# A change to a kernel

A Trainium2 kernel in raw Bass for eight cores. Each change is traced through the code before it is run; then its result is given, and at the end why.

## The inputs

From the reference program:

~~~python
kernel_name = 'mk_xattn_ffn_d2_seqx_r8_0dd54a'
~~~

The reference program's inputs, by name, type and shape, before any split over the cores:

~~~text
x: float32 [8, 256, 256]
ctx_2048: float32 [8, 64, 256]
L0_xattn_ln_w: float32 [256]
L0_xattn_ln_b: float32 [256]
L0_xattn_wq: float32 [2048, 256]
L0_xattn_wq_scale: float32 []
L0_xattn_q_in_scale: float32 [256]
L0_xattn_wqx: float32 [2048, 256]
L0_xattn_wqx_scale: float32 []
L0_xattn_qx_in_scale: float32 [256]
L0_xattn_wk: float32 [1024, 256]
L0_xattn_wk_scale: float32 []
L0_xattn_k_in_scale: float32 [256]
L0_xattn_wv: float32 [1024, 256]
L0_xattn_wv_scale: float32 []
L0_xattn_v_in_scale: float32 [256]
L0_xattn_w_kv_x: float32 [2048, 256]
L0_xattn_qln_w: float32 [128]
L0_xattn_qln_b: float32 [128]
L0_xattn_kln_w: float32 [128]
L0_xattn_kln_b: float32 [128]
L0_xattn_qxln_w: float32 [128]
L0_xattn_qxln_b: float32 [128]
L0_xattn_kxln_w: float32 [128]
L0_xattn_kxln_b: float32 [128]
L0_xattn_wproj: float32 [256, 4096]
L0_xattn_proj_w_scale: float32 []
L0_xattn_proj_in_scale: float32 []
L0_xattn_proj_smooth: float32 [4096]
L0_ffn_expert_bias: float32 [8]
L0_ffn_gate_w: float32 [8, 256]
L0_ffn_w1: float32 [8, 128, 256]
L0_ffn_w2: float32 [8, 256, 128]
L0_ffn_w3: float32 [8, 128, 256]
L0_ffn_sw1: float32 [128, 256]
L0_ffn_sw2: float32 [256, 128]
L0_ffn_sw3: float32 [128, 256]
L1_xattn_wq: float32 [256, 256]
L1_xattn_bq: float32 [256]
L1_xattn_wkv: float32 [512, 256]
L1_xattn_bkv: float32 [512]
L1_xattn_wp: float32 [256, 256]
L1_xattn_bp: float32 [256]
L1_ffn_select_weight: float32 [8, 256, 8]
L1_ffn_select_mean_diff: float32 [8, 256]
L1_ffn_imp_center: float32 [8]
L1_ffn_imp_slope: float32 [8]
L1_ffn_lora_update: float32 [8, 256, 8]
L1_ffn_lora_degen: float32 [8, 256, 8]
L1_ffn_bias_w: float32 [8, 256]
L1_ffn_debias_w: float32 [8, 256]
~~~

## The kernel

This version passes the check below. Parts that the changes do not touch are left out, as marked.

~~~python
import concourse.bass as bass
from concourse import mybir
from contextlib import ExitStack
import numpy as np
F32 = mybir.dt.float32
F32R = mybir.dt.float32r
BF16 = mybir.dt.bfloat16
F16 = mybir.dt.float16
U16 = mybir.dt.uint16
U32 = mybir.dt.uint32
ALU = mybir.AluOpType
ACT = mybir.ActivationFunctionType
AX = mybir.AxisListType
CORES = 8
B, S, SC, D, HD = 1, 256, 64, 256, 128
G, NH = 8, 16
KT = D // 128
TT = S // 128
NG = G * HD
EPS = 1e-5
FP8_MAX = 448.0
HEAD_SCALE = 1.0 / float(np.sqrt(HD))
Q_IN, QX_IN, K_IN, V_IN = range(4)
# ... lines 24 to 29 left out
        self.engine, self.semaphore, self.count = engine, semaphore, 0
    def tick(self, instruction):
        self.count += 1
        return instruction.then_inc(self.semaphore, 1)
    def settle(self):
        self.engine.wait_ge(self.semaphore, self.count)
# ... lines 36 to 38 left out
def keep_busy(nc, bank, ident, products):
    for _ in range(products):
        nc.tensor.matmul(bank[:, 0:128], ident[:], ident[:], start=True, stop=True)
def spread(column, shape):
    return column.unsqueeze(2).to_broadcast(shape)
class Programs:
# ... lines 45 to 51 stand in the diff
    K_BANKS, CK_BANK, V_BANK, CV_BANKS = ((2, 3), (6, 7)), 4, 5, (5, 4)
    CHUNK = 512
    HALF_G = CHUNK // HD
    w_out = sb("w_out", [128, 2 * NH, D], BF16)
    params = sb("params", [128, PARAMS])
    vin = params[:, 0:KT * 6].rearrange("p (t n) -> p t n", t=KT)
# ... lines 58 to 60 left out
    in_scale = sb("in_scale", [128, 4, KT])
    in_affine = sb("in_affine", [128, 4, KT, 2])
# ... lines 63 to 68 left out
    xs_hi, xs_lo = xs_parts[:, 0], xs_parts[:, 1]
    k_rstd = sb("k_rstd", [128, 2, TT, HALF_G])
    k_shift = sb("k_shift", [128, 2, HALF_G])
    kx_var = sb("kx_var", [2 * SC, HALF_G])
    kx_rstd = sb("kx_rstd", [2 * SC, HALF_G])
    kx_shift = sb("kx_shift", [2 * SC, HALF_G])
    kxT = sb("kxT", [128, HALF_G, 2, SC])
    vx = sb("vx", [2 * SC, NG])
    q_stats = sb("q_stats", [128, TT, 4, 3])
# ... lines 78 to 80 left out
    p = sb("p", [128, 2, TT, S])
# ... lines 82 to 84 left out
    pT = sb("pT", [128, 2, TT, S])
    pxT = sb("pxT", [TT * SC, 2, S])
    y = sb("y", [128, 2, 2 * S], BF16)
    clipped = sb("clipped", [128, 2, 2 * S], F16)
    cat = sb("cat", [128, CAT_SLOTS, 2, S], F16)
    kT, v, qT = (work[:, i * G * S:(i + 1) * G * S] for i in range(3))
    q_work = work[:, 3 * G * S:3 * G * S + 3 * TT * 4 * HD].rearrange("p (a t n) -> p a t n", a=3, t=TT)
    q_raw, q_norm = q_work[:, 0:2], q_work[:, 2]
    kT = kT.rearrange("p (g s) -> p g s", g=G)
# ... lines 94 to 98 left out
    y_in = early_sb("y_in", [128, 4, KT * S], BF16)
    clipped_in = early_sb("clipped_in", [128, 2, KT * S], F16)
    xq = early_sb("xq", [128, 2, KT, S], F16)
    k_stats = early_sb("k_stats", [128, 2, TT, HALF_G, 3])
    k_var = early_sb("k_var", [128, 2, TT, HALF_G])
    k_norm = early_sb("k_norm", [128, TT, NG])
    kx_stats = early_sb("kx_stats", [2 * SC, HALF_G, 3])
    kx_norm = early_sb("kx_norm", [2 * SC, CHUNK])
    ps_q, ps_s = ps[:, 0:2], ps[:, 2:4]
    ps_pxT = ps[:, 4, 0:128]
# ... lines 109 to 115 stand in the diff
    (params_in, ctx_in, w_kx_in, w_vx_in, w_k0_in, w_k1_in, w_v0_in, w_v1_in, w_out_in, x_in, consts_ready,
     scales_ready, exp_warmed, blocks_zeroed) = semaphores(
# ... lines 118 to 132 stand in the diff
     out_done) = semaphores("scores_done top_ready exp_ready p_ready pT_done pT_ready pv_done y_ready cat_ready out_done")
    dve_order, pool_order = semaphores("dve_order pool_order")
    def head(i):
        return 0 <= i < NH
    def scored(step):
        return {-2: 0, -1: -1}.get(step, step + 1)
    def group_at(step, ahead):
        g, odd = divmod(step + ahead, 2)
        return g if not odd and 0 <= g < G else None
    def raws_done(g):
        return TT * g
    def sync(sp):
        sp.dma_start(x[:], P["x"][0].rearrange("(p t) d -> p t d", p=128)).then_inc(x_in, 16)
        sp.dma_start(params[:], P["params"]).then_inc(params_in, 16)
        sp.dma_start(ctxT[:].rearrange("p t a s -> p (t a s)"), P["ctxT"]).then_inc(ctx_in, 16)
        for which, loaded in enumerate((w_kx_in, w_vx_in)):
            for half in range(2):
                sp.dma_start(w_kvx[:, which, half].rearrange("p t n -> p (t n)"), P["w_kvx"][which, half]
                             ).then_inc(loaded, 16)
    def gpsimd(pool, beside):
        pool_ticks = Ticks(pool, pool_order)
        tick, settle = pool_ticks.tick, pool_ticks.settle
        def keys_or_values_in(which, half, loaded):
            nc.gpsimd.dma_start(w_kv[:, which, half].rearrange("p t n -> p (t n)"), P["w_kv"][which, half]
                                ).then_inc(loaded, 16)
        def queries_in(g):
            nc.gpsimd.dma_start(w_q[:, g].rearrange("p t n -> p (t n)"), P["w_q"][g]).then_inc(w_q_in[g], 16)
        def output_in():
            nc.gpsimd.dma_start(w_out[:].rearrange("p c n -> p (c n)"), P["w_out"]).then_inc(w_out_in, 16)
        def power(var, out, var_ready, value, ready):
            pool.wait_ge(var_ready, value)
            rows, columns = out.shape
            nc.gpsimd.tensor_tensor(out, var, minus_half[0:rows, 0:columns], ALU.pow).then_inc(ready, 1)
# ... lines 166 to 172 left out
        def queries_normalised(g):
            pool.wait_ge(q_shift_ready, g + 1)
            wait(pool, qT_done, 2 * g)
            for j in range(4):
                cols = slice(j * HD, (j + 1) * HD)
                last = nc.gpsimd.tensor_scalar(q_norm[:, 0, cols], q_raw[:, g % 2, 0, cols], q_rstd[:, 0, j:j + 1],
                                               q_shift[:, j:j + 1], ALU.mult, ALU.add)
            last.then_inc(q_norm0_ready, 1)
        nc.gpsimd.memset(minus_half[:], -0.5).then_inc(consts_ready, 1)
        tick(nc.gpsimd.memset(ident[:], 0.0))
        keys_or_values_in(0, 0, w_k0_in)
        settle()
        nc.gpsimd.affine_select(out=ident[:], in_=ident[:], compare_op=ALU.not_equal, fill=1.0, base=0,
# ... lines 186 to 189 left out
        power(mv[:, :, 1], rstd[:], x_var_ready, 1, x_rstd_ready)
# ... lines 191 to 198 left out
        power(kx_var[:], kx_rstd[:], kx_var_ready, 1, kx_rstd_ready)
        keys_power(1)
        for g in range(4, G):
            queries_in(g)
        for n in STEPS:
            if (g := group_at(n, 4)) is not None:
                queries_power(g)
            if (g := group_at(n, 4)) is not None:
                queries_normalised(g)
# ... lines 208 to 220 stand in the diff
        def context_normalised():
            act.wait_ge(kx_shift_ready, 1)
            act.wait_ge(kx_rstd_ready, 1)
            for j in range(HALF_G):
                cols = slice(j * HD, (j + 1) * HD)
                last = nc.scalar.activation(kx_norm[:, cols], ps_kx[:, cols], ACT.Identity, scale=kx_rstd[:, j:j + 1],
                                            bias=kx_shift[:, j:j + 1])
            last.then_inc(kx_norm_ready, 1)
        def context_values_out(c):
            act.wait_ge(vx_done, c + 1)
            nc.scalar.activation(vx[:, c * CHUNK:(c + 1) * CHUNK], ps[:, CV_BANKS[c]], ACT.Copy
                                 ).then_inc(vx_ready, 1)
        def keys_normalised(half):
            act.wait_ge(k_shift_ready, half + 1)
            for j in range(HALF_G):
                at = half * CHUNK + j * HD
                last = nc.scalar.activation(k_norm[:, 0, at:at + HD], ps[:, K_BANKS[half][0], j * HD:(j + 1) * HD],
                                            ACT.Identity, scale=k_rstd[:, half, 0, j:j + 1],
                                            bias=k_shift[:, half, j:j + 1])
            last.then_inc(k_norm0_ready, 1)
        def keys_out(half):
            act.wait_ge(kT_done, 2 * half + 1)
            first = half * HALF_G
            nc.scalar.activation(kT[:, first:first + 2].rearrange("p g s -> p (g s)"), ps[:, K_BANKS[half][0]],
                                 ACT.Identity, scale=vec[:, 2:3], bias=vec[:, 3:4]).then_inc(kT0_ready, 1)
        def values_out(half):
            act.wait_ge(v_done, 2 * half + 1)
            nc.scalar.activation(v[:, 0, half * CHUNK:(half + 1) * CHUNK], ps[:, V_BANK], ACT.Copy
                                 ).then_inc(v0_ready, 1)
        def first_queries_normalised():
            act.wait_ge(q_shift_ready, 1)
            for j in range(4):
                cols = slice(j * HD, (j + 1) * HD)
                last = nc.scalar.activation(q_norm[:, 0, cols], ps_q[:, 0, cols], ACT.Identity,
                                            scale=q_rstd[:, 0, j:j + 1], bias=q_shift[:, j:j + 1])
            last.then_inc(q_norm0_ready, 1)
        def first_queries_out():
            act.wait_ge(qT_done, 1)
            nc.scalar.activation(qT[:, 0, 0, :], ps_q[:, 0, :], ACT.Identity, scale=q_affine[:, 0, 0:1],
                                 bias=q_affine[:, 0, 1:2]).then_inc(qT_ready, 1)
        def queries_raw(g):
            for t in range(TT):
                act.wait_ge(q_done, TT * g + t + 1)
                wait(act, (q_norm0_ready, q_norm1_ready)[t], g - 1)
                nc.scalar.activation(q_raw[:, g % 2, t, :], ps_q[:, t, :], ACT.Copy).then_inc(q_raw_ready, 1)
        def queries_out(g):
            for kind in range(2):
                act.wait_ge(qT_done, 2 * g + kind + 1)
                wait(act, scores_done, TT * (2 * g - 2))
                nc.scalar.activation(qT[:, g % 2, kind, :], ps_q[:, kind, :], ACT.Identity,
                                     scale=q_affine[:, kind, 0:1], bias=q_affine[:, kind, 1:2]).then_inc(qT_ready, 1)
        def exponentials(i):
            s = i % 2
            wait(act, pT_done, i - 1)
            for t in range(TT):
                act.wait_ge(top_ready, TT * i + t + 1)
                nc.scalar.activation(p[:, s, t], ps_s[:, t, 0:S], ACT.Exp, bias=top[:, s, t, 0:1],
                                     accum_out=total[:, s, t, 0:1])
                nc.scalar.activation(px[:, s, t], ps_s[:, t, S:S + SC], ACT.Exp, bias=top[:, s, t, 1:2],
# ... lines 280 to 288 left out
        def over_smooth(i):
            act.wait_ge(pv_done, i + 1)
            wait(act, cat_ready, i - 1)
            for part in range(2):
                c = part * NH + i
                last = nc.scalar.activation(y[:, i % 2, part * S:(part + 1) * S], ps_o[i][:, part, :], ACT.Copy,
# ... lines 295 to 297 left out
        nc.scalar.activation(exp_warm[:], minus_half[:, 0:1], ACT.Exp).then_inc(exp_warmed, 1)
        act.wait_ge(affine_ready, 1)
        act.wait_ge(zT_done, 1)
        input_scaled(0)
        input_scaled(1)
        act.wait_ge(scales_ready, 1)
# ... lines 304 to 328 stand in the diff
            if n >= 0 and head(scored(n)):
                exponentials(scored(n))
            if n == 0:
                act.wait_ge(blocks_zeroed, 1)
            if n == NH - 1:
# ... lines 334 to 339 left out
    def vector(dve, beside):
        ticks = Ticks(dve, dve_order)
        tick, settle = ticks.tick, ticks.settle
        def input_parameters():
            for kind in range(4):
                tick(nc.vector.tensor_scalar(inv_in[:, kind, :], vin[:, :, 2 + kind], FP8_SHIFT, None, ALU.mult))
# ... lines 346 to 348 left out
            for i, kind in enumerate(KINDS):
                last = nc.vector.tensor_tensor(in_affine[:, kind], vin[:, :, 0:2],
                                               spread(inv_in[:, kind], [128, KT, 2]), ALU.mult)
            last.then_inc(affine_ready, 1)
        def parameters():
            for kind in range(4):
                tick(nc.vector.tensor_scalar(in_scale[:, kind, :], vin[:, :, 2 + kind], sca[:, kind:kind + 1], FP8_SHIFT,
# ... lines 356 to 360 left out
            for kind in range(2):
                tick(nc.vector.tensor_scalar(q_affine[:, kind, :], vec[:, 4 * kind:4 * kind + 2], HEAD_SCALE, None,
                                             ALU.mult))
            settle()
            nc.vector.tensor_copy(in_scale[:, 0, 0:1], in_scale[:, 0, 0:1]).then_inc(scales_ready, 1)
        def statistics(src):
# ... lines 367 to 372 left out
            nc.vector.tensor_scalar(mv[:, :, 1], mv[:, :, 1], 1.0 + EPS, EPS * EPS, ALU.mult, ALU.add
                                    ).then_inc(x_var_ready, 1)
        def normalised():
            dve.wait_ge(x_rstd_ready, 1)
            for t in range(TT):
                last = nc.vector.tensor_scalar(z[:, t, :], x[:, t, :], mv[:, t, 0:1], rstd[:, t:t + 1],
                                               ALU.subtract, ALU.mult)
            last.then_inc(z_ready, 1)
        def fp8_rounded(values, clipped, out):
            tick(nc.vector.tensor_scalar(clipped, values, FP8_TOP, -FP8_TOP, ALU.min, ALU.max))
# ... lines 383 to 388 stand in the diff
            fp8_rounded(y_in[:, i], clipped_in[:, i % 2], xq[:, i % 2].rearrange("p k s -> p (k s)")
# ... lines 390 to 395 stand in the diff
                    in1=xs_hi[:, KINDS[i], kt, :].bitcast(F32), op0=ALU.mult, op1=ALU.subtract)
            last.then_inc(xs_ready, 1)
        def pair_statistics(stats, src):
            tick(nc.vector.bn_stats(stats.rearrange("p a n -> p (a n)"), src.rearrange("p (a f) -> p f a", a=2)))
# ... lines 400 to 410 stand in the diff
            dve.wait_ge(k_rstd_ready, half + 1)
            nc.vector.scalar_tensor_tensor(out=k_shift[:, half], in0=k_stats[:, half, 0, :, 1], scalar=-1.0,
                                           in1=k_rstd[:, half, 0], op0=ALU.mult, op1=ALU.mult
                                           ).then_inc(k_shift_ready, 1)
        def keys_normalised(half):
            for j in range(HALF_G):
                at = half * CHUNK + j * HD
                last = nc.vector.tensor_scalar(k_norm[:, 1, at:at + HD], ps[:, K_BANKS[half][1], j * HD:(j + 1) * HD],
                                               k_stats[:, half, 1, j, 1:2], k_rstd[:, half, 1, j:j + 1], ALU.subtract,
                                               ALU.mult)
            last.then_inc(k_norm1_ready, 1)
        def keys_out(half):
            dve.wait_ge(kT_done, 2 * half + 2)
            first = half * HALF_G + 2
            nc.vector.tensor_scalar(kT[:, first:first + 2].rearrange("p g s -> p (g s)"), ps[:, K_BANKS[half][1]],
                                    vec[:, 2:3], vec[:, 3:4], ALU.mult, ALU.add).then_inc(kT1_ready, 1)
        def values_out(half):
            dve.wait_ge(v_done, 2 * half + 2)
            nc.vector.tensor_copy(v[:, 1, half * CHUNK:(half + 1) * CHUNK], ps[:, V_BANK]).then_inc(v1_ready, 1)
        def context_statistics():
            dve.wait_ge(kx_done, 1)
            for j in range(0, HALF_G, 2):
                pair_statistics(kx_stats[:, j:j + 2], ps_kx[:, j * HD:(j + 2) * HD])
            variances(kx_var[:], kx_stats[:, :, 2], kx_var_ready)
        def context_shifts():
            dve.wait_ge(kx_rstd_ready, 1)
            nc.vector.scalar_tensor_tensor(out=kx_shift[:], in0=kx_stats[:, :, 1], scalar=-1.0, in1=kx_rstd[:],
                                           op0=ALU.mult, op1=ALU.mult).then_inc(kx_shift_ready, 1)
        def context_keys_out():
# ... lines 440 to 450 stand in the diff
                last = nc.vector.tensor_scalar(q_norm[:, 1, cols], ps_q[:, 1, cols], q_stats[:, 1, j, 1:2],
                                               q_rstd[:, 1, j:j + 1], ALU.subtract, ALU.mult)
            last.then_inc(q_norm1_ready, 1)
        def first_queries_out():
            dve.wait_ge(qT_done, 2)
            nc.vector.tensor_scalar(qT[:, 0, 1, :], ps_q[:, 1, :], q_affine[:, 1, 0:1], q_affine[:, 1, 1:2], ALU.mult,
                                    ALU.add).then_inc(qT_ready, 1)
        def query_statistics(g):
            for t in range(TT):
                dve.wait_ge(q_raw_ready, raws_done(g - 1) + t + 1)
                wait(dve, q_norm1_ready, g)
                for j in range(0, 4, 2):
                    pair_statistics(q_stats[:, t, j:j + 2], q_raw[:, g % 2, t, j * HD:(j + 2) * HD])
        def query_variances():
            variances(q_var[:], q_stats[:, :, :, 2], q_var_ready)
        def query_shifts(g):
            dve.wait_ge(q_rstd_ready, g + 1)
            wait(dve, q_norm0_ready, g)
            nc.vector.scalar_tensor_tensor(out=q_shift[:], in0=q_stats[:, 0, :, 1], scalar=-1.0, in1=q_rstd[:, 0, :],
                                           op0=ALU.mult, op1=ALU.mult).then_inc(q_shift_ready, 1)
        def queries_normalised(g):
            wait(dve, qT_done, 2 * g)
            for j in range(4):
                cols = slice(j * HD, (j + 1) * HD)
                last = nc.vector.tensor_scalar(q_norm[:, 1, cols], q_raw[:, g % 2, 1, cols], q_stats[:, 1, j, 1:2],
                                               q_rstd[:, 1, j:j + 1], ALU.subtract, ALU.mult)
            last.then_inc(q_norm1_ready, 1)
        def tops(i):
            s = i % 2
            for t in range(TT):
                dve.wait_ge(scores_done, TT * i + t + 1)
                nc.vector.tensor_reduce(top[:, s, t, 0:1], ps_s[:, t, 0:S], AX.X, ALU.max, negate=True)
                nc.vector.tensor_reduce(top[:, s, t, 1:2], ps_s[:, t, S:S + SC], AX.X, ALU.max, negate=True
# ... lines 484 to 499 left out
        def result(t):
            dve.wait_ge(out_done, NH)
            nc.vector.scalar_tensor_tensor(out=x1[:, t], in0=ps_out[:, t], scalar=out_scale[:, 0:1], in1=x[:, t],
                                           op0=ALU.mult, op1=ALU.add).then_inc(x1_ready, 1)
        dve.wait_ge(x_in, 16)
        statistics(x)
        dve.wait_ge(params_in, 16)
# ... lines 507 to 546 stand in the diff
                queries_normalised(1)
            if head(n - 2):
                output_rounded(n - 2)
            if (g := group_at(n, 5)) is not None:
                query_statistics(g)
            if n >= 0 and head(scored(n)):
                probabilities(scored(n))
            if (g := group_at(n, 4)) is not None and g != 1:
                query_shifts(g)
                queries_normalised(g)
            beside(n)
        return result
# ... lines 559 to 569 stand in the diff
            rows = slice(t * 128, (t + 1) * 128)
            for kt in range(KT):
                for n, part in enumerate((xs_hi, xs_lo)):
                    last = nc.tensor.matmul(out, part[:, kind, kt, rows], w[:, kt], start=kt + n == 0,
                                            stop=kt + n == KT)
            if done:
                last.then_inc(done, 1)
        def context_keys():
            pe.wait_ge(ctx_in, 16)
            pe.wait_ge(w_kx_in, 32)
            for kt in range(KT):
                for c in range(2):
                    last = nc.tensor.matmul(ps[c * SC:(c + 1) * SC, CK_BANK], ctxT[:, kt, 0],
                                            w_kvx[:, 0, c, kt], start=kt == 0, stop=kt == KT - 1,
                                            skip_group_check=True)
            last.then_inc(kx_done, 1)
        def context_keys_transposed():
            pe.wait_ge(kx_norm_ready, 1)
            for j in range(HALF_G):
                last = nc.tensor.transpose(ps[:, CK_BANK, j * 2 * SC:(j + 1) * 2 * SC],
                                           kx_norm[:, j * HD:(j + 1) * HD], ident[:])
            last.then_inc(kxT_done, 1)
        def context_values(c):
            pe.wait_ge((v1_ready, kxT_ready)[c], (2, 1)[c])
            pe.wait_ge(w_vx_in, 32)
            for kt in range(KT):
                last = nc.tensor.matmul(ps[:, CV_BANKS[c]], ctxT[:, kt].rearrange("p a s -> p (a s)"),
                                        w_kvx[:, 1, c, kt], start=kt == 0, stop=kt == KT - 1)
            last.then_inc(vx_done, 1)
        def keys(half):
            pe.wait_ge((w_k0_in, w_k1_in)[half], 16)
            pe.wait_ge(xs_ready, KINDS.index(K_IN) + 1)
            for t in range(TT):
                linear(ps[:, K_BANKS[half][t]], K_IN, t, w_kv[:, 0, half], k_done)
        def keys_transposed(half):
            pe.wait_ge(k_norm0_ready, half + 1)
            pe.wait_ge(k_norm1_ready, half + 1)
            for i in range(2):
# ... lines 608 to 612 left out
                last.then_inc(kT_done, 1)
        def values(t, half):
            pe.wait_ge((w_v0_in, w_v1_in)[half], 16)
            pe.wait_ge(xs_ready, KINDS.index(V_IN) + 1)
            if t:
                pe.wait_ge(v0_ready, half + 1)
            elif half:
                pe.wait_ge(v1_ready, half)
            linear(ps[:, V_BANK], V_IN, t, w_kv[:, 1, half], v_done)
        def queries(g):
            pe.wait_ge(w_q_in[g], 16)
            wait(pe, q_raw_ready, raws_done(g - 1))
            wait(pe, qT_ready, 2 if g == 1 else 2 * g - 2)
            places = [(n, t) for t in range(TT) for n in range(2)]
            for n, t in places if g else sorted(places):
                kind, cols = (Q_IN, QX_IN)[n], slice(n * 2 * HD, (n + 1) * 2 * HD)
                pe.wait_ge(xs_ready, KINDS.index(kind) + 1)
                linear(ps_q[:, t, cols], kind, t, w_q[:, g, :, cols], q_done if n else None)
# ... lines 631 to 642 left out
        def scores(i):
            g, s = divmod(i, 2)
            pe.wait_ge(qT_ready, 2 * g + 2)
            if i == 0:
                for ready in (kT0_ready, kT1_ready):
                    pe.wait_ge(ready, 1)
                pe.wait_ge(kxT_ready, 1)
            for t in range(TT):
# ... lines 651 to 653 left out
                nc.tensor.matmul(ps_s[:, t, S:S + SC], qT[:, g % 2, 1, rows], kxT[:, g % HALF_G, g // HALF_G], start=True, stop=True
                                 ).then_inc(scores_done, 1)
        def probabilities_transposed(i):
            s = i % 2
            wait(pe, pT_ready, i)
            if i == 0:
                pe.wait_ge(vx_ready, 2)
            for t in range(TT):
                pe.wait_ge(p_ready, TT * i + t + 1)
                rows = slice(t * 128, (t + 1) * 128)
                for k in range(TT):
                    nc.tensor.transpose(ps_pT[:, k, rows], p[:, s, t, k * 128:(k + 1) * 128], ident[:])
            nc.tensor.transpose(ps_pxT, px[:, s].rearrange("p t s -> p (t s)"), ident[:]).then_inc(pT_done, 1)
        def values_weighted(i):
            g, s = divmod(i, 2)
            cols = slice(g * HD, (g + 1) * HD)
# ... lines 670 to 672 left out
            if i == 0:
                for ready in (v0_ready, v1_ready, kT0_ready, kT1_ready):
# ... lines 675 to 678 left out
        def projected(i):
            pe.wait_ge(cat_ready, i + 1)
            if i == 0:
                pe.wait_ge(w_out_in, 16)
            for part in range(2):
                for t in range(TT):
                    last = nc.tensor.matmul(ps_out[:, t, :], cat[:, i % CAT_SLOTS, part, t * 128:(t + 1) * 128],
                                            w_out[:, part * NH + i, :], start=i + part + t == 0,
# ... lines 687 to 711 stand in the diff
                probabilities_transposed(n)
                values_weighted(n - 1)
                values_weighted(n)
            else:
                if head(n - 1) and n < NH:
                    values_weighted(n - 1)
                if head(n):
                    probabilities_transposed(n)
            if head(n - PROJECTED_LATER):
# ... lines 721 to 727 stand in the diff
def row_tile_layers(nc, sem, sb, ps, P, work, w_q, xs_parts, ctx2T, x1, x1_ready, ident, minus_half, freed, freed_at,
                    queries_done, queries_done_at, queries_left, queries_left_at, out, out_stored):
    E, HID = 8, 128
    NE = E + 1
    UNITS = TT * NE
# ... lines 733 to 751 left out
    p, pT = (work[:, i * TT * H * SC:(i + 1) * TT * H * SC] for i in range(2))
    p = p.rearrange("p (t n) -> p t n", t=TT)
    pT = pT.rearrange("p (t j s) -> p t j s", t=TT, j=PAIRS)
    z, x2, centered, rows, twice, kept, x2_biased, scaled, zT, rowsT = (
        work[:, 2 * TT * H * SC + i * TT * D:2 * TT * H * SC + (i + 1) * TT * D] for i in range(10))
# ... lines 757 to 782 left out
    half = sb("half", [128, TT, NE])
# ... lines 784 to 806 left out
    values = sb("values", [128, D])
# ... lines 808 to 842 left out
    def semaphores(prefix, names):
        return [sem(prefix + name) for name in names.split()]
    (moe_in, a1_in, f1_in, consts_ready, masks_made, w_whole_ready, diag_ready, own_ready, kk_done, kk_ready, vv_done,
     wT_done, wT_ready, scales_done, wp_scale_ready, bq_over_ready, k_blocks_ready, v_blocks_ready,
     late_order) = semaphores(
        "late_", "moe_in a1_in f1_in consts_ready masks_made w_whole_ready diag_ready own_ready kk_done kk_ready vv_done "
        "wT_done wT_ready scales_done wp_scale_ready bq_over_ready k_blocks_ready v_blocks_ready order")
    (m_var_ready, m_rstd_ready, z_ready, zT_done, zT_ready, logits_done, m_exp_ready, chosen_ready, up_high_in,
     up_low_ready, zT_high_ready, zT_low_ready, up_done, th_ready,
     h_ready, hT_done, hT_ready, down_done, x2_ready) = semaphores(
# ... lines 853 to 855 left out
    (a_var_ready, a_rstd_ready, whole_ready, wholeT_done, xT_ready, q_done, qT_ready, scores_done, shifted_ready,
     a_exp_ready, pT_done, pT_ready, o_done, o_whole_ready, oT_done, oqT_ready, out_done, biased_ready,
     x3_ready) = semaphores(
        "a1_", "var_ready rstd_ready whole_ready wholeT_done xT_ready q_done qT_ready scores_done shifted_ready "
        "exp_ready pT_done pT_ready o_done o_whole_ready oT_done oqT_ready out_done biased_ready x3_ready")
    (f_var_ready, f_rstd_ready, rows_ready, rowsT_done, rowsT_ready, zz_ready, dots_done, norm_ready, sq_ready,
     arg_ready, f_exp_ready, f_chosen_ready, cT_done, cT_ready, back_done, twice_ready, result_ready) = semaphores(
# ... lines 863 to 876 left out
    def sync(sp):
# ... lines 878 to 893 left out
        for t in range(TT):
            sp.wait_ge(result_ready, t + 1)
            sp.dma_start(out.rearrange("(p t) d -> p t d", p=128)[:, t], scaled[:, t]).then_inc(out_stored, 16)
        sp.wait_ge(out_stored, 16 * TT)
    def gpsimd(pool):
# ... lines 899 to 931 left out
        def biased(t):
            pool.wait_ge(x2_ready, t + 1)
            pool.wait_ge(a1_in, A1_IN)
            nc.gpsimd.tensor_tensor(x2_biased[:, t], x2[:, t], bp_rows[:], ALU.add).then_inc(biased_ready, 1)
        def twice_kept(t):
            pool.wait_ge(rows_ready, t + 1)
            nc.gpsimd.tensor_tensor(twice[:, t], x3[:, t], rows[:, t], ALU.add).then_inc(twice_ready, 1)
# ... lines 939 to 945 left out
        def up_highs():
            pool.wait_ge(queries_done, TT * UP_HIGH_GROUPS)
            nc.gpsimd.dma_start(all_up_high, P["up"]).then_inc(up_high_in, 16)
# ... lines 949 to 961 left out
    def scalar(act):
# ... lines 963 to 966 left out
        def keys_out():
            act.wait_ge(kk_done, 1)
            act.wait_ge(a1_in, A1_IN)
            for ot in range(OT):
                last = nc.scalar.activation(keysT[:, ot], ps[:, KK_BANK, ot * SC:(ot + 1) * SC], ACT.Identity,
                                            bias=bk[:, ot:ot + 1])
            last.then_inc(kk_ready, 1)
# ... lines 974 to 976 left out
        def rows_out(t):
            act.wait_ge(zT_done, t + 1)
# ... lines 979 to 1002 left out
        def queries_out(t):
            act.wait_ge(q_done, t + 1)
# ... lines 1005 to 1007 left out
            last.then_inc(qT_ready, 1)
# ... lines 1009 to 1033 left out
        def chosen_out():
            act.wait_ge(cT_done, 1)
            nc.scalar.activation(chosenT[:], ps[0:BACK, TURN_BANKS[0], 0:S], ACT.Copy).then_inc(cT_ready, 1)
# ... lines 1037 to 1077 left out
    def vector(dve):
        ticks = Ticks(dve, late_order)
        tick, settle = ticks.tick, ticks.settle
# ... lines 1081 to 1133 left out
        def variance_ready(layer, t, ready):
            settle()
            nc.vector.tensor_scalar(mv[:, layer, t, 1:2], mv[:, layer, t, 1:2], EPS, None, ALU.add).then_inc(ready, 1)
# ... lines 1137 to 1144 left out
        def experts_statistics(t):
            dve.wait_ge(x1_ready, t + 1)
# ... lines 1147 to 1187 left out
        def experts_added(t):
            dve.wait_ge(down_done, NE * (t + 1))
            nc.vector.tensor_tensor(x2[:, t], ps[:, SUM_BANKS[t], 0:D], x1[:, t], ALU.add).then_inc(x2_ready, 1)
# ... lines 1191 to 1240 left out
        def attention_added(t):
            dve.wait_ge(biased_ready, t + 1)
            settle()
            nc.vector.tensor_tensor(x3[:, t], scaled[:, t], x2_biased[:, t], ALU.add).then_inc(x3_ready, 1)
# ... lines 1245 to 1373 left out
    def tensor(pe):
# ... lines 1375 to 1400 left out
        def scales_along_rows():
            pe.wait_ge(diag_ready, 1)
            pe.wait_ge(consts_ready, 8)
            pe.wait_ge(x1_ready, TT)
# ... lines 1405 to 1410 left out
        def rows_transposed(t):
            pe.wait_ge(z_ready, t + 1)
# ... lines 1413 to 1434 left out
        def hidden_transposed(u):
            pe.wait_ge(h_ready, u + 1)
            wait(pe, hT_ready, u)
            nc.tensor.transpose(ps[:, HT_BANK, 0:128], h[:, u % 2], ident[:]).then_inc(hT_done, 1)
# ... lines 1439 to 1451 left out
        def queries(t):
            pe.wait_ge(xT_ready, t + 1)
            pe.wait_ge(bq_over_ready, 1)
            for ot in range(OT):
                cols = slice(ot * 128, (ot + 1) * 128)
                into = ps[:, CHAIN_BANKS[t], cols]
                for kt in range(KT):
                    nc.tensor.matmul(into, wT[:, 0, kt, cols], xT[:, t, kt], start=kt == 0, stop=False)
                last = nc.tensor.matmul(into, bq_over[:, cols], inv_row[:, t], start=False, stop=True)
            last.then_inc(q_done, 1)
        def scores(t, ot):
            pe.wait_ge(qT_ready, t + 1)
# ... lines 1464 to 1585 left out
def megakernel(nc, P, out):
    sem = nc.alloc_semaphore
    out_stored = sem("out_stored")
    with nc.cleanup_on_exit(), ExitStack() as kept:
        def kept_sb(name, shape, dt=F32):
            return kept.enter_context(nc.sbuf_tensor(name, shape, dt))
        x, x1 = kept_sb("x", [128, TT, D]), kept_sb("x1", [128, TT, D])
        ctxT = kept_sb("ctxT", [128, KT, 2, SC])
        ident = kept_sb("ident", [128, 128])
        minus_half = kept_sb("minus_half", [128, TT * G])
        work = kept_sb("work", [128, 3 * G * S + 3 * TT * 4 * HD])
# ... lines 1597 to 1615 stand in the diff
            attention0.sync(sp)
            late.sync(sp)
        @block.gpsimd
        def _(pool):
            beside, layers = late.gpsimd(pool)
            attention0.gpsimd(pool, beside)
            layers()
        @block.scalar
        def _(act):
            beside, layers = late.scalar(act)
# ... lines 1626 to 1628 left out
        def _(dve):
            beside, layers = late.vector(dve)
# ... lines 1631 to 1633 left out
        def _(pe):
            beside, layers = late.tensor(pe)
            attention0.tensor(pe, beside)
            layers()
def kernel(**inputs):
# ... lines 1639 to 1690 left out
    P = {name[3:]: nc.dram_tensor(name, a.shape, F32, kind="ExternalInput").ap() for name, a in cores[0].items()}
# ... lines 1692 to 1695 left out
~~~

## The check

Each version is built for the chip and then run in the instruction-level simulator with its race detector on. The run must end, and the outputs must be finite and agree with the reference within bounds. A version can fail by a data race, a semaphore race, a deadlock, NaN or inf, wrong values, a read of memory that it has not written, or a refusal by the build. The simulator fills memory that was never written with NaN and refuses most reads of bytes that still belong to an earlier tile. The race detector takes semaphore waits and drains, with what follows from them, as order. Queue order serves between TensorE's matmuls and transposes, except in the row-tile case below; on another engine it does not order a compute instruction's write after an earlier compute instruction's read, whatever the distance. It also counts as data races, when nothing orders them, two engines on one PSUM bank and 32-partition quadrant, reads included; two matmuls from different row tiles of one tiling mode into one bank and quadrant; and two Pool instructions in which different Q7 cores both read or both write the same 16 partitions, the cores being counted from each operand's start partition. A wait on an engine's compute instruction covers its earlier compute instructions. Most reads of SBUF or PSUM bytes last written under another tensor's name are refused, padding included.

## Change 1, to the kernel above

~~~diff
--- before.py
+++ after.py
@@ -45,7 +45,7 @@
     def __init__(self, sync, gpsimd, scalar, vector, tensor):
         self.sync, self.gpsimd, self.scalar, self.vector, self.tensor = sync, gpsimd, scalar, vector, tensor
 def attention_layer0(nc, sem, sb, early_sb, ps, P, work, w_q, xs_parts, x, ctxT, x1, x1_ready, ident, minus_half,
-                     kT_done, q_done, qT_ready):
+                     vx_done, q_done, qT_ready):
     PROJECTED_LATER, CAT_SLOTS = 3, 4
     STEPS = range(-2, NH + PROJECTED_LATER)
     KINDS = (K_IN, Q_IN, QX_IN, V_IN)
@@ -109,7 +109,7 @@
     ps_pT = ps[:, 5].rearrange("p (k s) -> p k s", k=TT)
     ps_o = [ps[:, b].rearrange("p (i s) -> p i s", i=2) for b in (*[6] * (NH - 1), 2)]
     ps_out = ps[:, 7].rearrange("p (t d) -> p t d", t=TT)
-    ps_zT = ps[:, 5].rearrange("p (k s) -> p k s", k=KT)
+    ps_zT = [ps[:, b, 0:S] for b in (5, 6)]
     ps_kx = ps[0:2 * SC, CK_BANK]
     def semaphores(names):
         return [sem("a0_" + name) for name in names.split()]
@@ -118,15 +118,15 @@
         "params_in ctx_in w_kx_in w_vx_in w_k0_in w_k1_in w_v0_in w_v1_in w_out_in x_in consts_ready scales_ready "
         "exp_warmed blocks_zeroed")
     w_q_in = [sem(f"a0_w_q{g}_in") for g in range(G)]
-    (x_var_ready, x_rstd_ready, z_ready, zT_done, affine_ready, y_in_ready, xq_ready, xs_hi_ready,
-     xs_ready) = semaphores("x_var_ready x_rstd_ready z_ready zT_done affine_ready y_in_ready xq_ready xs_hi_ready "
+    (x_var_ready, x_rstd_ready, z_ready, zT_done, affine_ready, y_in_ready, y_half_ready, xq_ready, xs_hi_ready,
+     xs_ready) = semaphores("x_var_ready x_rstd_ready z_ready zT_done affine_ready y_in_ready y_half_ready xq_ready xs_hi_ready "
                             "xs_ready")
-    (k_done, k_var_ready, k_rstd_ready, k_shift_ready, k_norm0_ready, k_norm1_ready, kT0_ready, kT1_ready, v_done,
-     v0_ready, v1_ready) = semaphores("k_done k_var_ready k_rstd_ready k_shift_ready k_norm0_ready k_norm1_ready "
+    (k_done, k_var_ready, k_rstd_ready, k_shift_ready, k_norm0_ready, k_norm1_ready, kT_done, kT0_ready, kT1_ready, v_done,
+     v0_ready, v1_ready) = semaphores("k_done k_var_ready k_rstd_ready k_shift_ready k_norm0_ready k_norm1_ready kT_done "
                                       "kT0_ready kT1_ready v_done v0_ready v1_ready")
-    (kx_done, kx_var_ready, kx_rstd_ready, kx_shift_ready, kx_norm_ready, kxT_done, kxT_ready, vx_done,
+    (kx_done, kx_var_ready, kx_rstd_ready, kx_shift_ready, kx_norm_ready, kxT_done, kxT_ready,
      vx_ready) = semaphores("kx_done kx_var_ready kx_rstd_ready kx_shift_ready kx_norm_ready kxT_done kxT_ready "
-                            "vx_done vx_ready")
+                            "vx_ready")
     (q_raw_ready, q_var_ready, q_rstd_ready, q_shift_ready, q_norm0_ready, q_norm1_ready, qT_done) = semaphores(
         "q_raw_ready q_var_ready q_rstd_ready q_shift_ready q_norm0_ready q_norm1_ready qT_done")
     (scores_done, top_ready, exp_ready, p_ready, pT_done, pT_ready, pv_done, y_ready, cat_ready,
@@ -208,13 +208,15 @@
             beside(n)
     def scalar(act, beside):
         def input_scaled(i):
-            for kt in range(KT):
-                last = nc.scalar.activation(y_in[:, i, kt * S:(kt + 1) * S], ps_zT[:, kt, :], ACT.Identity,
+            for kt in range(KT if i else 1):
+                if kt:
+                    act.wait_ge(y_half_ready, 1)
+                last = nc.scalar.activation(y_in[:, i, kt * S:(kt + 1) * S], ps_zT[kt], ACT.Identity,
                                             scale=in_affine[:, KINDS[i], kt, 0:1], bias=in_affine[:, KINDS[i], kt, 1:2])
             last.then_inc(y_in_ready, 1)
         def input_high(i):
             act.wait_ge(xq_ready, i + 1)
-            for kt in range(KT):
+            for kt in range(KT if i else 1):
                 last = nc.scalar.activation(xs_hi[:, KINDS[i], kt, :], xq[:, i % 2, kt, :], ACT.Copy,
                                             scale=in_scale[:, KINDS[i], kt:kt + 1])
             last.then_inc(xs_hi_ready, 1)
@@ -304,25 +306,27 @@
         input_high(0)
         input_scaled(2)
         input_high(1)
+        input_high(2)
         input_scaled(3)
-        input_high(2)
         input_high(3)
         keys_normalised(0)
-        keys_out(0)
         values_out(0)
         first_queries_normalised()
+        keys_out(0)
         context_normalised()
         first_queries_out()
         values_out(1)
         for n in STEPS:
             if n == -2:
                 exponentials(0)
+                keys_normalised(1)
                 queries_raw(1)
-                keys_normalised(1)
-                for c in range(2):
-                    context_values_out(c)
                 keys_out(1)
-            if (g := group_at(n, 5)) is not None:
+                context_values_out(0)
+            if n == -1:
+                queries_raw(2)
+                context_values_out(1)
+            if (g := group_at(n, 5)) is not None and n >= 0:
                 queries_raw(g)
             if g := group_at(n, 2):
                 queries_out(g)
@@ -383,6 +387,18 @@
             settle()
             return nc.vector.tensor_scalar(out.bitcast(U16), clipped.bitcast(U16), FP8_TIES, FP8_TIES, ALU.add,
                                            ALU.subtract)
+        def first_input_scaled():
+            dve.wait_ge(affine_ready, 1)
+            dve.wait_ge(zT_done, 1)
+            kind, kt = KINDS[0], 1
+            nc.vector.tensor_scalar(y_in[:, 0, kt * S:(kt + 1) * S], ps_zT[kt], in_affine[:, kind, kt, 0:1],
+                                    in_affine[:, kind, kt, 1:2], ALU.mult, ALU.add).then_inc(y_half_ready, 1)
+            dve.wait_ge(y_half_ready, 1)
+        def first_input_high():
+            dve.wait_ge(xq_ready, 1)
+            kind, kt = KINDS[0], 1
+            tick(nc.vector.tensor_scalar(xs_hi[:, kind, kt, :], xq[:, 0, kt, :], in_scale[:, kind, kt:kt + 1], None,
+                                         ALU.mult))
         def input_rounded(i):
             dve.wait_ge(y_in_ready, i + 1)
             wait(dve, xs_ready, i - 1)
@@ -390,6 +406,8 @@
                         ).then_inc(xq_ready, 1)
         def input_low(i):
             dve.wait_ge(xs_hi_ready, i + 1)
+            if i == 0:
+                settle()
             for kt in range(KT):
                 last = nc.vector.scalar_tensor_tensor(
                     out=xs_lo[:, KINDS[i], kt, :], in0=xq[:, i % 2, kt, :], scalar=in_scale[:, KINDS[i], kt:kt + 1],
@@ -400,11 +418,11 @@
         def variances(var, stats, ready):
             settle()
             nc.vector.tensor_scalar(var, stats, 1.0 / HD, EPS, ALU.mult, ALU.add).then_inc(ready, 1)
-        def key_statistics(half):
-            for t in range(TT):
-                dve.wait_ge(k_done, 2 * half + t + 1)
-                for j in range(0, HALF_G, 2):
-                    pair_statistics(k_stats[:, half, t, j:j + 2], ps[:, K_BANKS[half][t], j * HD:(j + 2) * HD])
+        def key_statistics(half, t):
+            dve.wait_ge(k_done, 2 * half + t + 1)
+            for j in range(0, HALF_G, 2):
+                pair_statistics(k_stats[:, half, t, j:j + 2], ps[:, K_BANKS[half][t], j * HD:(j + 2) * HD])
+        def key_variances(half):
             variances(k_var[:, half].rearrange("p t g -> p (t g)"),
                       k_stats[:, half].rearrange("p t g n -> p (t g) n")[:, :, 2], k_var_ready)
         def key_shifts(half):
@@ -440,11 +458,10 @@
             dve.wait_ge(kxT_done, 1)
             nc.vector.tensor_scalar(kxT[:].rearrange("p g a s -> p (g a s)"), ps[:, CK_BANK], vec[:, 6:7], vec[:, 7:8],
                                     ALU.mult, ALU.add).then_inc(kxT_ready, 1)
-        def first_query_statistics():
-            for t in range(TT):
-                dve.wait_ge(q_done, t + 1)
-                for j in range(0, 4, 2):
-                    pair_statistics(q_stats[:, t, j:j + 2], ps_q[:, t, j * HD:(j + 2) * HD])
+        def first_query_statistics(t):
+            dve.wait_ge(q_done, t + 1)
+            for j in range(0, 4, 2):
+                pair_statistics(q_stats[:, t, j:j + 2], ps_q[:, t, j * HD:(j + 2) * HD])
         def first_queries_normalised():
             for j in range(4):
                 cols = slice(j * HD, (j + 1) * HD)
@@ -507,40 +524,47 @@
         input_parameters()
         normalised()
         parameters()
+        first_input_scaled()
         input_rounded(0)
+        first_input_high()
         input_rounded(1)
         input_low(0)
         input_rounded(2)
         input_low(1)
+        key_statistics(0, 0)
         input_low(2)
         input_rounded(3)
-        key_statistics(0)
-        first_query_statistics()
+        key_statistics(0, 1)
+        key_variances(0)
+        first_query_statistics(0)
+        input_low(3)
+        key_shifts(0)
+        first_query_statistics(1)
         query_variances()
-        key_shifts(0)
+        keys_normalised(0)
         context_statistics()
-        keys_normalised(0)
-        input_low(3)
         query_shifts(0)
         first_queries_normalised()
+        context_shifts()
         keys_out(0)
-        context_shifts()
+        values_out(0)
         first_queries_out()
-        values_out(0)
         context_keys_out()
-        key_statistics(1)
-        values_out(1)
-        key_shifts(1)
-        keys_normalised(1)
+        for t in range(TT):
+            key_statistics(1, t)
+        key_variances(1)
         for n in STEPS:
             if head(scored(n)):
                 tops(scored(n))
             if (g := group_at(n, 4)) is not None and g != 1:
                 query_variances()
             if n == -2:
+                key_shifts(1)
                 probabilities(0)
+                keys_normalised(1)
                 query_statistics(1)
                 query_variances()
+                values_out(1)
                 keys_out(1)
             if n == -1:
                 query_shifts(1)
@@ -559,11 +583,11 @@
     def tensor(pe, beside):
         def rows_transposed():
             pe.wait_ge(consts_ready, 2)
-            keep_busy(nc, ps[:, 0], ident, 18)
+            keep_busy(nc, ps[:, 0], ident, 11)
             pe.wait_ge(z_ready, 1)
             for t in range(TT):
                 for kt in range(KT):
-                    last = nc.tensor.transpose(ps_zT[:, kt, t * 128:(t + 1) * 128], z[:, t, kt * 128:(kt + 1) * 128],
+                    last = nc.tensor.transpose(ps_zT[kt][:, t * 128:(t + 1) * 128], z[:, t, kt * 128:(kt + 1) * 128],
                                                ident[:])
             last.then_inc(zT_done, 1)
         def linear(out, kind, t, w, done):
@@ -687,25 +711,26 @@
                                             stop=i == NH - 1 and part == 1, skip_group_check=True)
             last.then_inc(out_done, 1)
         rows_transposed()
-        keep_busy(nc, ps[:, 0], ident, 28)
+        keep_busy(nc, ps[:, 0], ident, 13)
         keys(0)
         queries(0)
         context_keys()
+        values(0, 0)
         keys(1)
-        values(0, 0)
         keys_transposed(0)
         values(1, 0)
         queries_transposed(0)
         context_keys_transposed()
         values(0, 1)
-        values(1, 1)
         for n in STEPS:
             if n == -2:
                 scores(0)
                 queries(1)
-                for c in range(2):
-                    context_values(c)
+                values(1, 1)
                 keys_transposed(1)
+                context_values(0)
+                queries(2)
+                context_values(1)
             if n >= 0 and head(scored(n)):
                 scores(scored(n))
             if n == NH - 1:
@@ -721,7 +746,7 @@
                 projected(n - PROJECTED_LATER)
             if g := group_at(n, 3):
                 queries_transposed(g)
-            if (g := group_at(n, 6)) is not None:
+            if (g := group_at(n, 6)) is not None and n >= 0:
                 queries(g)
             beside(n)
     return Programs(sync=sync, gpsimd=gpsimd, scalar=scalar, vector=vector, tensor=tensor)
@@ -1597,19 +1622,19 @@
         ps = kept.enter_context(nc.psum_tensor("ps", [128, 8, 512], F32))
         w_q = kept_sb("w_q", [128, G, KT, 4 * HD], F32R)
         xs_parts = kept_sb("xs_parts", [128, 2, 4, KT, S], F32R)
-        x1_ready, kT_done, q_done, qT_ready = (
-            sem(name) for name in ("x1_ready", "a0_kT_done", "a0_q_done", "a0_qT_ready"))
+        x1_ready, vx_done, q_done, qT_ready = (
+            sem(name) for name in ("x1_ready", "a0_vx_done", "a0_q_done", "a0_qT_ready"))
         with ExitStack() as early:
             def sb(name, shape, dt=F32):
                 return kept.enter_context(nc.sbuf_tensor("a0_" + name, shape, dt))
             def early_sb(name, shape, dt=F32):
                 return early.enter_context(nc.sbuf_tensor("a0_" + name, shape, dt))
             attention0 = attention_layer0(nc, sem, sb, early_sb, ps, P, work, w_q, xs_parts, x, ctxT, x1, x1_ready, ident,
-                                          minus_half, kT_done, q_done, qT_ready)
+                                          minus_half, vx_done, q_done, qT_ready)
         def late_sb(name, shape, dt=F32):
             return kept.enter_context(nc.sbuf_tensor("late_" + name, shape, dt))
-        late = row_tile_layers(nc, sem, late_sb, ps, P, work, w_q, xs_parts, ctxT, x1, x1_ready, ident, minus_half, kT_done,
-                               2 * TT, q_done, TT * G, qT_ready, 2 * G, out[0], out_stored)
+        late = row_tile_layers(nc, sem, late_sb, ps, P, work, w_q, xs_parts, ctxT, x1, x1_ready, ident, minus_half, vx_done,
+                               2, q_done, TT * G, qT_ready, 2 * G, out[0], out_stored)
         block = kept.enter_context(nc.Block())
         @block.sync
         def _(sp):
~~~

### Trace

1. Hunks in order.
   - Signature: `vx_done` replaces `kT_done`.
   - `ps_zT` becomes `ps[:, b, 0:S]` in banks 5 and 6.
   - Semaphore lists: `y_half_ready` added, `kT_done` local, `vx_done` external.
   - ACT: `input_scaled(0)` and `input_high(0)` do only kt 0; `input_high(2)`, `keys_out(0)`, `keys_normalised(1)`, `queries_raw(2)` and the context values are reordered.
   - DVE: new `first_input_scaled` and `first_input_high`, a `settle()` in `input_low(0)`, statistics split per t, long reorder.
   - PE: shorter `keep_busy`; `values(0, 0)` before `keys(1)`; `values(1, 1)`, `queries(2)` and the context values rearranged.
   - Late layers: freed by `vx_done` at 2 instead of `kT_done` at 4.

2. Names. The x tuple has ten targets, and its string has ten with `y_half_ready` after `y_in_ready`. The k tuple has twelve targets and twelve names, `kT_done` seventh in both. The kx tuple and string both lose `vx_done`, which `megakernel` allocates as `a0_vx_done`. No name is allocated twice.

3. Input kind 0. ACT writes y_in[:,0,0:256] from bank 5 and raises `y_in_ready` to 1. DVE writes columns 256:512 from bank 6, raises `y_half_ready`, then waits for it itself. `input_rounded(0)` reads both halves: `dve.wait_ge(y_in_ready, 1)` covers the ACT half and the self-wait the other. Do ACT and DVE meet in bank 6? `input_scaled(1)` at kt 1 first runs `act.wait_ge(y_half_ready, 1)`, so ACT enters after DVE. DVE never reads bank 5 here. `in_affine` is covered by `affine_ready`, the transposes by `zT_done`.

4. xs_hi kind 0. ACT writes kt 0, DVE writes kt 1 after `wait_ge(xq_ready, 1)`, with `tick`. `input_low(0)` reads both: `xs_hi_ready` at 1 and `settle()` order them. PE sees the DVE half through `xs_ready`, raised after that settle. `input_rounded(2)` overwrites xq slot 0 after `xs_ready` at 1, hence after all slot-0 readers. The operands are legal: fp16 SBUF in, fp32 [P,1] scalar, F32R out, the output type DVE already writes in `xs_lo`. `in_scale` was settled in `parameters()`, and the trailing copy touches only kind 0, column 0, while K_IN is 2.

5. Numerically, a multiply then an add instead of one fused step can move a bf16 rounding on half of one input. That is a last-bit difference before a rounding to fp8, not a different formula.

6. Input cycles. ACT now runs high(1), high(2), scaled(3), high(3). high(2) needs `xq_ready` 3, from rounded(2), which needs `y_in_ready` 3 (scaled(2), earlier) and `xs_ready` 1 (low(0), earlier on DVE). DVE's `key_statistics(0, 0)` comes before low(2) and needs only `keys(0)`, which asks `xs_ready` 1. rounded(3) needs `xs_ready` 2, done by low(1). `first_query_statistics(0)` needs `q_done` 1, thus `xs_ready` 3, done by low(2). low(3) needs `xs_hi_ready` 4, which ACT raises before its first key wait. No cycle.

7. Does `keys(1)`, which writes banks 6 and 7, overwrite z still being read in bank 6? Beside the wait for its weights, its own wait is only `xs_ready` 1, so this looks dangerous. PE now issues `values(0, 0)` earlier, and that waits `xs_ready` 4. That count follows high(3), which ACT runs after scaled(3), the last reader of banks 5 and 6. So the wait in `values(0, 0)` closes bank 5, and the move of `values(0, 0)` before `keys(1)` closes bank 6.

8. Middle of the prologue. ACT `values_out(0)` needs `v_done` 1, issued before `keys_transposed(0)`. `first_queries_normalised` needs `q_shift_ready` 1; DVE reaches `query_shifts(0)` after `keys_normalised(0)` and `context_statistics`, both fed by earlier PE work. `context_shifts` now precedes DVE `keys_out(0)`, so `context_normalised` has its input. `values(1, 0)` needs `v0_ready` 1, already supplied. `values(0, 1)` needs `v1_ready` 1 from DVE `values_out(0)`, after `v_done` 2. Pool lines 191 to 198 are left out; the var producers keep the order key 0, query 0, context, key 1.

9. Step -2. PE: `scores(0)`, `queries(1)`, `values(1, 1)` needing `v0_ready` 2 (ACT raises it before the loop), `keys_transposed(1)`, `context_values(0)`, `queries(2)`, `context_values(1)`. DVE: tops(0), `key_shifts(1)`, probabilities(0), `keys_normalised(1)`, query statistics, `values_out(1)`, `keys_out(1)`. ACT: exponentials(0), `keys_normalised(1)`, `queries_raw(1)`, `keys_out(1)`, `context_values_out(0)`. `k_shift_ready` 2 is raised before DVE waits for exponentials. `query_statistics(1)` needs `q_raw_ready` 1 and 2, and ACT reaches them with `q_done` 3 and 4. `context_values(0)` needs `v1_ready` 2, raised before DVE waits for `kT_done` 4. `queries(2)` needs `q_raw_ready` 2, already met. All waits resolve.

10. Banks there. Bank 5: ACT reads v 3, then `v0_ready` 2 admits `values(1, 1)`, DVE reads, then `v1_ready` 2 admits `context_values(0)`. Bank 4: `kxT_ready` 1 admits `context_values(1)`. `probabilities_transposed(0)` waits `vx_ready` 2 before reusing banks 4 and 5. Banks 6 and 7: `keys_transposed(1)` waits both norm counts at 2; DVE's statistics read of bank 6 precedes `k_shift_ready` 2, which ACT waits for.

11. Is `queries(2)` or `queries_raw(2)` run twice? Formerly group_at(-2,6) and group_at(-1,5) gave g = 2 at the same steps; the `n >= 0` guards suppress these. At n = 0, group_at(0,6) gives 3; at n = 1, group_at(1,5) gives 3. Counts stay 2 per group, so `raws_done` holds. `queries_transposed(1)` still comes a step after `queries(2)`; its lines are left out.

12. Freed memory. Old `kT_done` 4 marked the last reader of `k_norm`. `context_values(1)` now follows `keys_transposed(1)` and `values(1, 1)` on PE, and matmuls complete in program order as the Trainium skill's TensorE page states. So `vx_done` 2 covers them, and through them the DVE, Pool and ACT users of `k_stats`, `k_var`, `xq` and `kx_stats`. Its count ends at exactly 2. Raising it needs nothing an engine supplies after `beside(-2)`. The late waits themselves are left out.

13. Weighing: no printed line leaves an access unordered or a wait unmet. The riskiest new access is `keys(1)` into bank 6 over the transposed z, closed by `pe.wait_ge(xs_ready, KINDS.index(V_IN) + 1)` in the earlier `values(0, 0)`. The remaining risk lies in unseen late code keyed to `freed`. The forecast is a pass.

Verdict before the run: it passes the check (chance of passing: 86 in 100).

### Result

The version passed the check. It also gave the right result on a Trainium2 chip.

## Why change 1 passed

A near version failed with a data race:

~~~text
PsumBankConflict: PSUM bank conflict (core 0): PE WRITE(ps) and the earlier Activation READ(ps) both use PSUM bank 4, partitions 0-31, and nothing orders them: the earlier instruction is Activation instruction #13 and engine PE is only synchronized with Activation instructions through #11.
Prior Instruction I-244 : ACT Activation wait:S[a0_y_half_ready]>=1 out=[dt.bfloat16@a0_y_in_set+1792:[[2048, 128], [1, 256]]] in=[dt.float32@ps_set+2048:[[4096, 128], [1, 256]], dt.float32@a0_in_affine_set+15:[[16, 128], [1, 1]], dt.float32@a0_in_affine_set+14:[[16, 128], [1, 1]], 0] func=ActivationFunctionType.Identity  update:S[a0_y_in_ready]++1
[cut]
~~~

From that version to this one (the hunks that bear on the fault; 4 others are left out):

~~~diff
--- before.py
+++ after.py
@@ -110,5 +110,5 @@
     ps_o = [ps[:, b].rearrange("p (i s) -> p i s", i=2) for b in (*[6] * (NH - 1), 2)]
     ps_out = ps[:, 7].rearrange("p (t d) -> p t d", t=TT)
-    ps_zT = [ps[:, b, 0:S] for b in (5, 4)]
+    ps_zT = [ps[:, b, 0:S] for b in (5, 6)]
     ps_kx = ps[0:2 * SC, CK_BANK]
     def semaphores(names):
~~~

The version holds because each bank that receives the transposed z is rewritten only after its last reader is ordered before PE. The weakest place is the half moved by `ps_zT = [ps[:, b, 0:S] for b in (5, 6)]`. ACT reads it at kt 1 up to `input_scaled(3)`, and PE rewrites bank 6 in `keys(1)`, whose own waits give only `xs_ready` 1. The new order puts `values(0, 0)` first, and its `pe.wait_ge(xs_ready, KINDS.index(V_IN) + 1)` asks for 4. That count follows `input_high(3)`, which ACT runs after `input_scaled(3)`.

The near version used `(5, 4)`. Its message names a PE write and an ACT read of bank 4: `I-244`, waiting on `a0_y_half_ready` and writing `a0_y_in` from offset 1792, so kind index 3, kt 1, `input_scaled(3)`. Bank 4 is `CK_BANK`, and in the printed PE order its first writer after the transposes is `context_keys()`, which waits only `ctx_in` and `w_kx_in`. It follows `queries(0)`, whose `xs_ready` 3 covers `input_high(2)` but not the later `input_scaled(3)`: Activation known through #11, read at #13. The rule is the checker's and the PSUM page's: two engines on one bank and quadrant need an order, reads included.

The trace in hindsight. Step 7 decided it: `values(0, 0)` before `keys(1)` supplies `xs_ready` 4, which closes banks 5 and 6. Step 10 rightly carries bank 5 through `v0_ready` 2 and `v1_ready` 2.

Recounted: ten x names, twelve k names, y_in offset 1792 = 3 × 512 + 256, `vx_done` 2 from two calls. In step 8, that Pool takes the variances in the producers' order rested on left-out lines, and step 12 rested on left-out late waits; the pass settles both for the simulator. The right result on the chip, beside the check's bounds, shows that the rounding difference of step 5 did no harm in these runs.

To carry over. When a PSUM tile is moved to another bank, find the first later TensorE writer of that bank and check that a wait at or before it in PE order covers the last ACT or DVE read, as `values(0, 0)` does here for bank 6.
